# A change to a kernel

A Trainium2 kernel in Tile for eight cores. Each change is traced through the code before it is run; then its result is given, and at the end why.

## The inputs

From the reference program:

~~~python
kernel_name = 'mk_prb_d1_jaxref_r4_a04eaa'
~~~

The reference program's inputs, by name, type and shape, before any split over the cores:

~~~text
L0_attn_hidden_states: bfloat16 [4, 1024, 256]
L0_attn_Wq: bfloat16 [256, 256]
L0_attn_bq: bfloat16 [256]
L0_attn_Wk: bfloat16 [256, 256]
L0_attn_bk: bfloat16 [256]
L0_attn_Wv: bfloat16 [256, 256]
L0_attn_bv: bfloat16 [256]
L0_attn_Wo: bfloat16 [256, 256]
L0_attn_bo: bfloat16 [256]
L0_attn_emb_rel_k: bfloat16 [1, 9, 16]
L0_attn_emb_rel_v: bfloat16 [1, 9, 16]
L0_ffn_gate_w: bfloat16 [256, 8]
L0_ffn_gate_b: bfloat16 [8]
L0_ffn_w1: bfloat16 [8, 256, 1024]
L0_ffn_w3: bfloat16 [8, 256, 1024]
L0_ffn_w2: bfloat16 [8, 1024, 256]
~~~

## The kernel

This version passes the check below.

~~~python
import ml_dtypes
import numpy as np
import concourse.bass as bass
from concourse import bass_isa
import concourse.dve_ops as dve_ops
from concourse import mybir
from concourse.bass import IndirectOffsetOnAxis
from concourse.libnrt import PhysicalAddress, logical_to_physical_core_id
from concourse.replica_groups import get_dma_mask_from_physical
BF = mybir.dt.bfloat16
F32 = mybir.dt.float32
I32 = mybir.dt.int32
U32 = mybir.dt.uint32
ALU = mybir.AluOpType
AF = mybir.ActivationFunctionType
AX = mybir.AxisListType
PSUM = bass.MemoryType.PSUM
LIMIT = 72.0
DRAM = bass.MemoryType.DRAM
ENG = mybir.EngineType
def input_shard_spec():
    return {"L0_attn_hidden_states": (("core_a", "core_b"), None, None)}
def chip_route(node, src, dst):
    ps = logical_to_physical_core_id(src, node)
    pd = logical_to_physical_core_id(dst, node)
    return get_dma_mask_from_physical(ps, pd), PhysicalAddress.from_phys(pd)
def constants():
    p = np.arange(128)
    w = np.arange(136)
    ident = np.eye(128)
    bmask = ((w[None] - p[:, None] >= 0) & (w[None] - p[:, None] <= 8)).astype(float)
    upp = (p[:, None] < p[None]).astype(float)
    ones = np.ones((128, 128))
    selc = np.zeros((128, 32))
    selc[p, p % 16] = 1
    den4 = np.zeros((128, 4))
    den4[32 * np.arange(4) + 16, np.arange(4)] = 1
    hm = np.zeros((128, 2, 4))
    hm[p, (p // 16) % 2, p // 32] = 1
    hg4 = np.zeros((128, 4))
    hg4[p, p // 32] = 1
    sel8 = (p[:, None] // 16 == np.arange(32)[None] % 8).astype(float)
    cb = np.concatenate([ident, bmask, upp, ones, selc, den4, sel8], 1)
    em = np.zeros((2, 128, 8))
    for q in range(4):
        em[0, :, 4 + q] = p <= q
        em[1, :, q] = p >= 124 + q
    mq = 0.25 * np.stack([(p // 16) % 2 == z for z in range(2)], 1)
    cf = np.concatenate([mq, np.tile(512.0 * np.arange(8), (128, 1)), hm.reshape(128, 8), hg4, np.tile(np.arange(512.0), (128, 1))], 1)
    r, c, m = np.arange(16), np.arange(16), np.arange(9)
    c9 = ((c[None, None] - r[None, :, None] + 4) % 16 == m[:, None, None]).astype(float)
    cv = np.zeros((9, 16, 4, 32))
    cv[:, :, :, :16] = c9[:, :, None, :]
    c9 = np.concatenate([c9.reshape(9, 256), cv.reshape(9, 2048)], 1)
    b = ml_dtypes.bfloat16
    return cb.astype(b), em.astype(b), cf.astype(np.float32), c9.astype(b)
def kernel(tc, ins, outs):
    nc = tc.nc
    V, S, G, T, SP = nc.vector, nc.scalar, nc.gpsimd, nc.tensor, nc.sync
    a = {k[8:] if k.startswith("L0_attn_") else k[7:]: v for k, v in ins.items()}
    out = outs[0]
    x = a["hidden_states"]
    cb_np, em_np, cf_np, c9_np = constants()
    cb_d = nc.inline_tensor(cb_np, name="cb_d")
    em_d = nc.inline_tensor(em_np, name="em_d")
    cf_d = nc.inline_tensor(cf_np, name="cf_d")
    c9_d = nc.inline_tensor(c9_np, name="c9_d")
    from contextlib import ExitStack
    with ExitStack() as ctx:
        def pool(name, bufs=1, **k):
            return ctx.enter_context(tc.tile_pool(name=name, bufs=bufs, **k))
        cst = pool("cst")
        dram = pool("dram", space=DRAM)
        wk = pool("wk", bufs=2)
        pp = pool("pp", bufs=6)
        wA = pool("wA", bufs=4)
        wX = pool("wX", bufs=3)
        psS = pool("psS", bufs=3, space=PSUM)
        psO = pool("psO", bufs=1, space=PSUM)
        psM = pool("psM", bufs=1, space=PSUM)
        sched = ExitStack()
        sched.enter_context(tc.manual_schedule())
        def ct(shape, dt=BF, name=None):
            return cst.tile(shape, dt, name=name)
        def mbank(shape, dt=F32, name="mb"):
            return psM.tile(shape, dt, name=name, tag="m")
        def sbank(shape, dt=F32, name="sb"):
            return psS.tile(shape, dt, name=name, tag="s")
        cb = ct([128, 588], name="cb")
        S.dma_start(out=cb[:, 0:128], in_=cb_d[:, 0:128])
        ident, bmask = cb[:, 0:128], cb[:, 128:264]
        upp, ones = cb[:, 264:392], cb[:, 392:520]
        selc, den4, sel8 = cb[:, 520:552], cb[:, 552:556], cb[:, 556:588]
        wq, wk_, wv = (ct([128, 2, 256], name=n) for n in ("wq", "wk_", "wv"))
        def load_w(eng, t, nm):
            eng.dma_start(out=t[:], in_=a[nm][:, :].rearrange("(k p) f -> p k f", p=128))
        pid = SP.partition_id()
        half = SP.snap(pid % 2)
        x_sb = ct([128, 8, 256], name="x_sb")
        SP.dma_start(out=x_sb[:, 0:4, :], in_=x[0, bass.ds(half * 512, 512), :].rearrange("(k p) d -> p k d", p=128))
        SP.dma_start(out=x_sb[:, 5:8, :], in_=x[0, bass.ds(640 - half * 640, 384), :].rearrange("(k p) d -> p k d", p=128))
        SP.dma_start(out=x_sb[:, 4, :], in_=x[0, bass.ds(512 - half * 128, 128), :])
        load_w(S, wq, "Wq")
        cf = ct([128, 534], F32, name="cf")
        bqk = ct([128, 4], name="bqk")
        S.dma_start(out=bqk[:, 0:2], in_=a["bq"][:].rearrange("(g p) -> p g", p=128), allow_slow_non_contiguous=True)
        S.dma_start(out=cf[:, 0:22], in_=cf_d[:, 0:22])
        ek9 = ct([9, 8, 16], name="ek9")
        ekp = a["emb_rel_k"][0, :, :]
        S.dma_start(out=ek9[:], in_=bass.AP(ekp.tensor, ekp.offset, [[16, 9], [0, 8], [1, 16]]))
        c9 = ct([9, 256], name="c9")
        S.dma_start(out=c9[:, 0:256], in_=c9_d[:, 0:256])
        load_w(S, wk_, "Wk")
        S.dma_start(out=bqk[:, 2:4], in_=a["bk"][:].rearrange("(g p) -> p g", p=128), allow_slow_non_contiguous=True)
        load_w(SP, wv, "Wv")
        SP.dma_start(out=cb[:, 128:588], in_=cb_d[:, 128:588])
        emask = ct([128, 8], name="emask")
        SP.dma_start(out=emask[:], in_=em_d[bass.ds(half, 1), :, :].rearrange("o p n -> p (o n)"), allow_slow_non_contiguous=True)
        bvb = ct([128, 256], name="bvb")
        SP.dma_start(out=bvb[:], in_=a["bv"][:].partition_broadcast(128))
        gw = ct([128, 2, 8], name="gw")
        SP.dma_start(out=gw[:], in_=a["gate_w"][:, :].rearrange("(k p) e -> p k e", p=128))
        gbb = ct([128, 8], name="gbb")
        SP.dma_start(out=gbb[:], in_=a["gate_b"][:].partition_broadcast(128))
        SP.dma_start(out=cf[:, 22:534], in_=cf_d[:, 22:534])
        wt = {}
        def load_w13(e, z):
            t = wA.tile([128, 2, 1024], BF, name=("w1t", "w3t")[z])
            SP.dma_start(out=t[:], in_=a[("w1", "w3")[z]][e].rearrange("(k p) f -> p k f", p=128))
            wt[e] = wt.get(e, ()) + (t,)
        def load_w2(e):
            w2t = wA.tile([128, 8, 256], BF, name="w2t")
            SP.dma_start(out=w2t[:], in_=a["w2"][e].rearrange("(k p) f -> p k f", p=128))
            wt[e] = wt[e] + (w2t,)
        load_w13(0, 0)
        load_w13(0, 1)
        rs_d = dram.tile([4, 16, 4, 512], BF, name="rs_d")
        vs = ct([128, 8, 16, 32], name="vs")
        G.memset(vs[:], 0.0)
        G.memset(vs[:, :, :, 16:17], 1.0)
        rsr = [ct([128, 4 + 2048 + 4], name=f"rsr{i}") for i in range(2)]
        for t_ in rsr:
            G.memset(t_[:, 0:4], 0.0)
            G.memset(t_[:, 2052:2056], 0.0)
        hall = ct([128, 4, 8, 512], name="hall")
        hT = [hall[:, i] for i in range(4)]
        y_sb = ct([128, 2, 4, 256], name="y_sb")
        V.memset(hT[0], 0.0)
        wps = sbank([128, 512], name="warm")
        for _ in range(17):
            T.matmul(out=wps[:], lhsT=hT[0][:, 0, 0:128], rhs=hT[0][:, 0, :], start=True, stop=True, skip_group_check=True)
        S.preload_act_table_set("natural_log_exp_and_others")
        epst = ct([128, 1], F32, name="epst")
        V.memset(epst[:], 1e-5)
        st = ct([128, 8, 6], F32, name="st")
        mv = ct([128, 8, 2], F32, name="mv")
        rstd = ct([128, 8], F32, name="rstd")
        lnv = ct([128, 8], F32, name="lnv")
        hi = ct([128, 8, 256], name="hi")
        xT = ct([128, 2, 1024], name="xT")
        def stats(ks):
            for k in ks:
                V.bn_stats(out=st[:, k, :], in_=x_sb[:, k, :])
            for k in ks:
                V.bn_aggr(out=mv[:, k, :], in_=st[:, k, :])
        def rstds(k0, k1):
            S.activation(out=lnv[:, k0:k1], in_=mv[:, k0:k1, 1], func=AF.Ln, bias=epst[:])
            S.activation(out=rstd[:, k0:k1], in_=lnv[:, k0:k1], func=AF.Exp, scale=-0.5)
        def normalise(ks, eng):
            for k in ks:
                eng.tensor_scalar(out=hi[:, k, :], in0=x_sb[:, k, :], scalar1=mv[:, k, 0:1], scalar2=rstd[:, k:k + 1], op0=ALU.subtract, op1=ALU.mult)
        def transposes(ks, src, dst, bank):
            n = len(ks)
            ps = bank([128, 2, n * 128], BF, name="trp")
            for i, k in enumerate(ks):
                for d in range(2):
                    T.transpose(out=ps[:, d, i * 128:(i + 1) * 128], in_=src[:, k, d * 128:(d + 1) * 128], identity=ident)
            k0 = ks[0]
            return ps, (dst[:, :, k0 * 128:(k0 + n) * 128])
        qm = ct([128, 2, 2, 512], name="qm")
        kT = ct([128, 2, 1024], name="kT")
        bqkf = ct([128, 4], F32, name="bqkf")
        bqm = ct([128, 1], F32, name="bqm")
        def proj_q(gg, bank, act=False, c0=0, n=512):
            ps = bank([128, n], name="qps")
            cs = slice(c0, c0 + n)
            for k in range(2):
                T.matmul(out=ps[:], lhsT=wq[:, k, gg * 128:(gg + 1) * 128], rhs=xT[:, k, cs], start=k == 0, stop=k == 1)
            for z in range(2):
                if z and act:
                    return lambda: S.activation(out=qm[:, gg, z, cs], in_=ps[:], func=AF.Identity, bias=bqm[:], scale=cf[:, 1:2])
                else:
                    V.tensor_scalar(out=qm[:, gg, z, cs], in0=ps[:], scalar1=bqkf[:, gg:gg + 1], scalar2=cf[:, z:z + 1], op0=ALU.add, op1=ALU.mult)
        def proj_k(gg, bank, act, c0, n=512):
            ps = bank([128, n], name="kps")
            cs = slice(c0, c0 + n)
            for c in range(0, n, 512):
                for k in range(2):
                    T.matmul(out=ps[:, c:c + 512], lhsT=wk_[:, k, gg * 128:(gg + 1) * 128], rhs=xT[:, k, c0 + c:c0 + c + 512], start=k == 0, stop=k == 1)
            if act:
                S.activation(out=kT[:, gg, cs], in_=ps[:], func=AF.Identity, bias=bqkf[:, 2 + gg:3 + gg])
            else:
                V.tensor_scalar(out=kT[:, gg, cs], in0=ps[:], scalar1=bqkf[:, 2 + gg:3 + gg], scalar2=None, op0=ALU.add)
        def proj_v(ts, bank=mbank):
            ps = bank([128, len(ts), 256], name="vps")
            for i, t in enumerate(ts):
                for k in range(2):
                    T.matmul(out=ps[:, i, :], lhsT=xT[:, k, t * 128:(t + 1) * 128], rhs=wv[:, k, :], start=(i % 2 == 0 and k == 0), stop=k == 1, skip_group_check=True)
            n = len(ts)
            V.tensor_tensor(out=vs[:, ts[0]:ts[0] + n, :, 0:16], in0=ps[:].rearrange("p t (h d) -> p t h d", d=16),
                            in1=bvb[:].rearrange("p (h d) -> p h d", d=16).unsqueeze(1).to_broadcast([128, n, 16, 16]), op=ALU.add)
        e2 = ct([128, 256], name="e2")
        ek = ct([128, 2, 16, 4, 16], name="ek")
        def build_ek():
            ps = mbank([128, 256], name="ekps")
            T.matmul(out=ps[:], lhsT=ek9[:].rearrange("m h d -> m (h d)"), rhs=c9[:, 0:256], start=True, stop=True)
            return lambda: V.tensor_copy(out=e2[:], in_=ps[:])
        def mask_ek(z):
            for g in range(4):
                V.tensor_scalar(out=ek[:, z, :, g, :], in0=e2[:].rearrange("p (r c) -> p r c", c=16), scalar1=cf[:, 10 + 4 * z + g:11 + 4 * z + g], scalar2=None, op0=ALU.mult)
        at_t = {}
        def rel_k(hg, bank=mbank):
            gg, z = hg // 2, hg % 2
            rs = wk.tile([64, 512], BF, name="rs_sb")
            n = 512
            for c0 in range(0, 512, n):
                ps = bank([64, n], name="rsps")
                for r in range(16):
                    T.matmul(out=ps[:, r::16], lhsT=ek[:, z, r].rearrange("p g c -> p (g c)"), rhs=qm[:, gg, z, c0 + r:c0 + n:16], start=r == 0, stop=True, skip_group_check=True)
                V.tensor_copy(out=rs[:, c0:c0 + n], in_=ps[:])
            SP.dma_start(out=rs_d[hg].rearrange("c g i -> g c i"), in_=rs[:])
            s = rs_d[hg]
            SP.dma_start(out=rsr[hg % 2][:, 4:2052], in_=bass.AP(s.tensor, s.offset, [[0, 8], [2048, 16], [1, 2048]]))
        def rel_mask(hg, R=None):
            R = R or rsr[hg % 2]
            at = wk.tile([128, 4, 4, 136], BF, name="at")
            ate = wk.tile([128, 4, 8], BF, name="ate")
            r4 = R[:, 4:2052].rearrange("p (g i) -> p g i", g=4)
            for z, sl in ((0, r4[:, :, 0:4]), (1, r4[:, :, 508:512])):
                V.tensor_tensor(out=ate[:, :, 4 * z:4 * z + 4], in0=sl, in1=emask[:, 4 * z:4 * z + 4].unsqueeze(1).to_broadcast([128, 4, 4]), op=ALU.mult)
            s = R[:, 0:136]
            V.tensor_tensor(out=at[:], in0=bass.AP(s.tensor, s.offset, [list(s.ap[0]), [512, 4], [128, 4], [1, 136]]),
                            in1=bmask.unsqueeze(1).unsqueeze(1).to_broadcast([128, 4, 4, 136]), op=ALU.mult)
            at_t[hg] = (at, ate)
        ek_copy = build_ek()
        stats([0, 1, 2, 3])
        rstds(0, 4)
        stats([5, 6, 7, 4])
        normalise([0, 1, 2, 3], V)
        rstds(4, 8)
        ps, dst = transposes([0, 1, 2, 3], hi, xT, sbank)
        normalise([5, 6, 7, 4], V)
        V.tensor_copy(out=dst, in_=ps[:])
        ps, dst = transposes([4, 5, 6, 7], hi, xT, sbank)
        S.activation(out=dst, in_=ps[:], func=AF.Copy)
        V.tensor_copy(out=bqkf[:], in_=bqk[:])
        V.tensor_tensor(out=bqm[:], in0=bqkf[:, 0:1], in1=cf[:, 1:2], op=ALU.mult)
        ek_copy()
        mask_ek(0)
        q1 = proj_q(0, sbank, True)
        proj_k(0, sbank, True, 512)
        q1()
        rel_k(0, sbank)
        ev9 = ct([9, 16], name="ev9")
        wo = ct([128, 4, 256], name="wo")
        bob = ct([128, 256], name="bob")
        y_d = dram.tile([4096, 256], BF, name="y_d")
        c9v_box = []
        def loads_a():
            c9v_box.append(wk.tile([128, 4, 512], BF, name="sel")[0:9].rearrange("p a b -> p (a b)"))
            SP.dma_start(out=c9v_box[0], in_=c9_d[:, 256:2304])
            SP.dma_start(out=ev9[:], in_=a["emb_rel_v"][0, :, :])
            load_w13(1, 0)
            load_w13(1, 1)
        def loads_a2():
            load_w2(0)
            load_w2(1)
            SP.dma_start(out=bob[:], in_=a["bo"][:].partition_broadcast(128))
            for e in (2, 3):
                load_w13(e, 0)
                load_w13(e, 1)
                load_w2(e)
        def loads_b():
            for g in range(4):
                for gg in range(2):
                    SP.dma_start(out=wo[32 * g:32 * g + 16, 2 * gg:2 * gg + 2, :],
                                 in_=a["Wo"][128 * gg + 32 * g:128 * gg + 32 * g + 32, :].rearrange("(z d) f -> d z f", d=16))
        ev2 = ct([128, 256], name="ev2")
        evt = ct([128, 16, 4, 32], name="evt")
        def build_ev():
            c9v = c9v_box[0]
            ps = mbank([128, 256], name="evps")
            for r in range(16):
                T.matmul(out=ps[:, r * 16:(r + 1) * 16], lhsT=c9v[:, r * 128:(r + 1) * 128], rhs=ev9[:], start=r == 0, stop=True, skip_group_check=True)
            V.tensor_copy(out=ev2[:], in_=ps[:])
            for g in range(4):
                V.tensor_scalar(out=evt[:, :, g, 0:16], in0=ev2[:].rearrange("p (r d) -> p r d", d=16), scalar1=cf[:, 18 + g:19 + g], scalar2=None, op0=ALU.mult)
        iot = cf[:, 22:534]
        xr = ct([128, 4, 256], F32, name="xr")
        x32 = xr
        lo = ct([128, 4, 256], name="lo")
        lT = ct([128, 2, 512], name="lT")
        lg = ct([128, 4, 8], F32, name="lg")
        cw = ct([128, 4, 2], F32, name="cw")
        pm = ct([128, 4, 8], F32, name="pm")
        ixu = ct([128, 2, 4], U32, name="ixu")
        msk = ct([128, 4, 8], F32, name="msk")
        mskb = ct([128, 4, 8], name="mskb")
        oh = ct([128, 2, 4, 8], F32, name="oh")
        posb = ct([128, 5, 8], F32, name="posb")
        def gate_lo():
            for k in range(4):
                G.tensor_scalar(out=x32[:, k, :], in0=x_sb[:, k, :], scalar1=mv[:, k, 0:1], scalar2=rstd[:, k:k + 1], op0=ALU.subtract, op1=ALU.mult)
            for k in range(4):
                G.tensor_tensor(out=lo[:, k, :], in0=x32[:, k, :], in1=hi[:, k, :], op=ALU.subtract)
        def gate_tr():
            ps, dst = transposes([0, 1, 2, 3], lo, lT, mbank)
            V.tensor_copy(out=dst, in_=ps[:])
        def gate_logits():
            lgp = mbank([128, 4, 8], name="lgp")
            for tt in range(4):
                n = 0
                for src in (xT, lT):
                    for k in range(2):
                        T.matmul(out=lgp[:, tt, :], lhsT=src[:, k, tt * 128:(tt + 1) * 128], rhs=gw[:, k, :], start=(tt == 0 and n == 0), stop=n == 3, skip_group_check=True)
                        n += 1
            V.tensor_tensor(out=lg[:], in0=lgp[:], in1=gbb[:].unsqueeze(1).to_broadcast([128, 4, 8]), op=ALU.add)
            mx = ct([128, 4, 8], F32, name="mx")
            mi = ct([128, 4, 8], U32, name="mi")
            for tt in range(4):
                V.max(out=mx[:, tt, :], in_=lg[:, tt, :])
            for tt in range(4):
                V.max_index(out=mi[:, tt, :], in_max=mx[:, tt, :], in_values=lg[:, tt, :])
            mif = ct([128, 4, 2], F32, name="mif")
            V.tensor_copy(out=mif[:], in_=mi[:, :, 0:2])
            for z in range(2):
                V.tensor_tensor(out=oh[:, z], in0=iot[:, 0:8].unsqueeze(1).to_broadcast([128, 4, 8]), in1=mif[:, :, z:z + 1].to_broadcast([128, 4, 8]), op=ALU.is_equal)
            V.tensor_tensor(out=msk[:], in0=oh[:, 0], in1=oh[:, 1], op=ALU.add)
            V.tensor_copy(out=mskb[:], in_=msk[:])
            dl = ct([128, 4], F32, name="dl")
            V.tensor_tensor(out=dl[:], in0=mx[:, :, 1], in1=mx[:, :, 0], op=ALU.subtract)
            ed = ct([128, 4], F32, name="ed")
            e1 = ct([128, 4], F32, name="e1")
            def late():
                S.activation(out=ed[:], in_=dl[:], func=AF.Exp)
                V.tensor_scalar(out=e1[:], in0=ed[:], scalar1=1.0, scalar2=None, op0=ALU.add)
                V.reciprocal(out=cw[:, :, 0], in_=e1[:])
                V.tensor_tensor(out=cw[:, :, 1], in0=cw[:, :, 0], in1=ed[:], op=ALU.mult)
            return late
        cni = ct([1, 5, 8], I32, name="cni")
        def gate_pos():
            pos = mbank([128, 5, 8], name="pos")
            for tt in range(5):
                for t2 in range(min(tt, 3) + 1):
                    T.matmul(out=pos[:, tt, :], lhsT=upp if t2 == tt else ones, rhs=mskb[:, t2, :], start=(tt == 0 and t2 == 0), stop=t2 == min(tt, 3), skip_group_check=True)
            V.tensor_copy(out=posb[:], in_=pos[:])
            cn = ct([1, 5, 8], F32, name="cn")
            V.tensor_scalar(out=cn[:, 0, :], in0=posb[0:1, 4, :], scalar1=1.0, scalar2=None, op0=ALU.max)
            for z, th in ((1, 128.5), (2, 256.5)):
                for zz, lo_, hi_ in ((z, 1.0, 256.0), (z + 2, 2.0, 128.0)):
                    V.tensor_scalar(out=cn[:, zz, :], in0=posb[0:1, 4, :], scalar1=th, scalar2=hi_ - lo_, op0=ALU.is_gt, op1=ALU.mult)
                    V.tensor_scalar(out=cn[:, zz, :], in0=cn[:, zz, :], scalar1=lo_, scalar2=None, op0=ALU.add)
            V.tensor_copy(out=cni[:], in_=cn[:])
            V.tensor_scalar(out=pm[:], in0=posb[:, 0:4, :], scalar1=1.0, scalar2=None, op0=ALU.add)
            V.tensor_tensor(out=pm[:], in0=pm[:], in1=msk[:], op=ALU.mult)
            V.tensor_scalar(out=pm[:], in0=pm[:], scalar1=-1.0, scalar2=None, op0=ALU.add)
        def gate_index():
            ixf = ct([128, 2, 4], F32, name="ixf")
            tmp8 = ct([128, 2, 4, 8], F32, name="tmp8")
            pe5 = ct([128, 4, 8], F32, name="pe5")
            V.tensor_tensor(out=pe5[:], in0=posb[:, 0:4, :], in1=cf[:, 2:10].unsqueeze(1).to_broadcast([128, 4, 8]), op=ALU.add)
            for z in range(2):
                V.tensor_tensor(out=tmp8[:, z], in0=pe5[:], in1=oh[:, z], op=ALU.mult)
            V.tensor_reduce(out=ixf[:], in_=tmp8[:], axis=AX.X, op=ALU.add)
            V.tensor_copy(out=ixu[:], in_=ixf[:])
        sr = {}
        def load_counts(nm, z):
            e, et = {"pe": (T, ENG.PE), "act": (S, ENG.Activation), "dve": (V, ENG.DVE)}[nm]
            _, vals = nc.values_load_multi_w_load_instructions(cni[0:1, z + 2 if nm == "pe" and z else z, :], engines=[et], min_val=1, max_val=512, skip_runtime_bounds_check_because="n is clamped to [1, 512] on DVE")
            for i0 in (0, 4):
                regs = [e.shape_register(z * 8 + i0 + i) for i in range(4)]
                e.move_shape(regs, [[(1, vals[i0 + i])] for i in range(4)])
                for i in range(4):
                    sr[nm, z, i0 + i] = regs[i]
        xgt, selt = {}, {}
        def gather(e):
            dv = sr["dve", 0, e]
            sel = wk.tile([128, 4, 512], BF, name="sel")
            for tt in range(4):
                V.tensor_scalar(out=sel[:, tt, :].shape_from_register(dv), in0=iot.shape_from_register(dv), scalar1=pm[:, tt, e:e + 1], scalar2=None, op0=ALU.is_equal)
            xg = wX.tile([128, 2, 512], BF, name="xg")
            xgt[e] = xg
            selt[e] = sel
        class Gather:
            def __init__(self, e):
                self.e = e
            def fill(self):
                e = self.e
                dp, dv = sr["pe", 0, e], sr["dve", 0, e]
                ps = sbank([128, 2, 512], name="gps")
                for k in range(2):
                    for tt in range(4):
                        T.matmul(out=ps[:, k, :].shape_from_register(dp), lhsT=hi[:, tt, k * 128:(k + 1) * 128], rhs=selt[e][:, tt, :].shape_from_register(dp), start=tt == 0, stop=tt == 3)
                for k in range(2):
                    V.tensor_copy(out=xgt[e][:, k, :].shape_from_register(dv), in_=ps[:, k, :].shape_from_register(dv))
                if e % 4 < 2:
                    gather(e + 2)
            def act(self):
                pass
            def post(self, mid):
                for f in mid:
                    f()
        class FFN:
            def __init__(self, e, f2):
                self.e, self.f2 = e, f2
            def fill(self):
                dp = sr["pe", 0, self.e]
                w1t, w3t = wt[self.e][:2]
                self.p2 = []
                for ft in (2 * self.f2, 2 * self.f2 + 1):
                    p2 = sbank([128, 2, 512], name="hps")
                    for z, w in enumerate((w1t, w3t)):
                        for k in range(2):
                            T.matmul(out=p2[:, z, :].shape_from_register(dp), lhsT=w[:, k, ft * 128:(ft + 1) * 128], rhs=xgt[self.e][:, k, :].shape_from_register(dp), start=k == 0, stop=k == 1)
                    self.p2.append(p2)
            def act(self):
                da, dv = sr["act", 0, self.e], sr["dve", 0, self.e]
                for i, p2 in enumerate(self.p2):
                    sl = wk.tile([128, 512], BF, name="sl")
                    S.activation(out=sl[:].shape_from_register(da), in_=p2[:, 0, :].shape_from_register(da), func=AF.Silu)
                    V.custom_op(dve_ops.TENSOR_MUL_SAT, out=hT[self.e % 4][:, 2 * self.f2 + i, :].shape_from_register(dv), in0=p2[:, 1, :].shape_from_register(dv),
                                in1=sl[:].shape_from_register(dv), s0=3.38e38, s1=-3.38e38)
            def post(self, mid):
                for f in mid:
                    f()
        pend = []
        yT = [lo[:].rearrange("p (k a) d -> p k (a d)", k=2), lT[:]]
        def y_piece(e, p):
            h, w2t = hT[e % 4], wt[e][2]
            if p < 2:
                dp = sr["pe", 0, e]
                ps = mbank([128, 512], name="yps")
                for ft in range(8):
                    T.matmul(out=ps[:].shape_from_register(dp), lhsT=w2t[:, ft, p * 128:(p + 1) * 128], rhs=h[:, ft, :].shape_from_register(dp), start=ft == 0, stop=ft == 7)
                def evac():
                    V.tensor_copy(out=yT[e % 2][:, p, :].shape_from_register(sr["dve", 0, e]), in_=ps[:].shape_from_register(sr["dve", 0, e]))
                    if p == 1 and e < 4:
                        load_w2(e + 4)
                pend.append(evac)
                return
            ps = mbank([128, 4, 256], BF, name="ytp")
            zs = (0, 1, 2, 2)
            for s_ in range(4):
                for k in range(2):
                    o, i = ps[:, s_, k * 128:(k + 1) * 128], ident
                    if s_:
                        o, i = (v.shape_from_register(sr["pe", zs[s_], e]) for v in (o, i))
                    T.matmul(out=o, lhsT=yT[e % 2][:, k, s_ * 128:(s_ + 1) * 128], rhs=i, start=True, stop=True, is_transpose=True)
            def evac():
                for s_ in range(4):
                    o, i = y_sb[:, e % 2, s_, :], ps[:, s_, :]
                    if s_:
                        o, i = (v.shape_from_register(sr["dve", zs[s_], e]) for v in (o, i))
                    V.tensor_copy(out=o, in_=i)
                SP.dma_start(out=y_d[e * 512:(e + 1) * 512, :].rearrange("(s p) d -> p s d", p=128), in_=y_sb[:, e % 2])
            pend.append(evac)
        aT = ct([128, 4, 512], name="aT")
        O_t, pb_t, us_t, on_t = {}, {}, {}, {}
        def win(t):
            w0, w1 = max(0, 128 * t - 4), min(512, 128 * t + 132)
            return w0, w1, w0 - (128 * t - 4)
        def prob_window(hg, t, Ps):
            if t <= 4 and hg not in pb_t:
                pb_t[hg] = (wk.tile([128, 4, 4, 136], BF, name="pb"), wk.tile([128, 4, 8], BF, name="pbe"))
            for u in range(2):
                P = Ps[u]
                gs = slice(2 * u, 2 * u + 2)
                E = V
                if t < 4:
                    w0, w1, o = win(t)
                    n = w1 - w0
                    V.tensor_tensor(out=pb_t[hg][0][:, gs, t, o:o + n], in0=P[:, :, w0:w1], in1=bmask[:, o:o + n].unsqueeze(1).to_broadcast([128, 2, n]), op=ALU.mult)
                elif t == 4:
                    for zz in range(2):
                        V.tensor_tensor(out=pb_t[hg][1][:, gs, 4 * zz:4 * zz + 4], in0=P[:, :, 508 * zz:508 * zz + 4],
                                        in1=emask[:, 4 * zz:4 * zz + 4].unsqueeze(1).to_broadcast([128, 2, 4]), op=ALU.mult)
        class Attn:
            def __init__(self, hg, t, first, last):
                self.hg, self.t, self.first, self.last = hg, t, first, last
                self.pre, self.mid, self.end = [], [], []
            def fill(self):
                hg, t = self.hg, self.t
                gg, z = hg // 2, hg % 2
                self.S = [sbank([128, 2, 512], name="s_ps") for _ in range(2)]
                for _ in range(1):
                    T.matmul(out=self.S[0][:, 0, :], lhsT=ident, rhs=qm[:, gg, z, :], start=True, stop=True, skip_group_check=True)
                if t <= 4:
                    at, ate = at_t[hg]
                    for g in range(4):
                        bank = self.S[g // 2][:, g % 2, :]
                        if t < 4:
                            w0, w1, o = win(t)
                            T.matmul(out=bank[:, w0:w1], lhsT=ident, rhs=at[:, g, t, o:o + w1 - w0], start=True, stop=False, skip_group_check=True)
                        else:
                            T.matmul(out=bank[:, 0:4], lhsT=ident, rhs=ate[:, g, 0:4], start=True, stop=False, skip_group_check=True)
                            T.matmul(out=bank[:, 508:512], lhsT=ident, rhs=ate[:, g, 4:8], start=False, stop=False, skip_group_check=True)
                for g in range(4):
                    T.matmul(out=self.S[g // 2][:, g % 2, :], lhsT=kT[32 * g:32 * g + 32, gg, t * 128:(t + 1) * 128], rhs=qm[32 * g:32 * g + 32, gg, z, :],
                             start=t > 4, stop=True, tile_position=(32 * g, 0), skip_group_check=True)
            def act(self):
                hg, t = self.hg, self.t
                self.P = []
                for u in range(2):
                    P = pp.tile([128, 2, 512], BF, name="P", tag="P")
                    S.activation(out=P[:], in_=self.S[u][:], func=AF.Exp)
                    self.P.append(P)
            def post(self, mid):
                hg, t = self.hg, self.t
                gg, z = hg // 2, hg % 2
                prob_window(hg, t, self.P)
                for f in mid:
                    f()
                if self.first:
                    O_t[hg] = psO.tile([128, 512], F32, name="O", tag="o")
                O = O_t[hg]
                if self.last and hg:
                    relv_mm(hg)
                for g in range(4):
                    T.matmul(out=O[32 * g:32 * g + 32, :], lhsT=vs[:, t, 8 * gg + 2 * g + z, :], rhs=self.P[g // 2][:, g % 2, :],
                             start=self.first, stop=self.last, tile_position=(0, 32 * g), skip_group_check=True)
                if self.last:
                    on = wk.tile([128, 512], BF, name="on")
                    V.tensor_copy(out=on[:], in_=O[:])
                    on_t[hg] = on
        def u_mm(hg):
            ups = mbank([128, 512], name="ups")
            pb, pbe = pb_t[hg]
            for t in range(5):
                pieces = [(*win(t), pb)] if t < 4 else [(0, 4, 0, pbe), (508, 512, 4, pbe)]
                for w0, w1, o, src in pieces:
                    for g in range(4):
                        rhs = src[:, g, t, o:o + w1 - w0] if t < 4 else src[:, g, o:o + 4]
                        T.matmul(out=ups[32 * g:32 * g + 32, w0:w1], lhsT=selc, rhs=rhs, start=t == 0, stop=True, tile_position=(0, 32 * g), skip_group_check=True)
            us = wk.tile([128, 512], BF, name="us")
            V.tensor_copy(out=us[:], in_=ups[:])
            us_t[hg] = us
        def relv_mm(hg):
            O, us = O_t[hg], us_t[hg]
            for r in range(16):
                T.matmul(out=O[:, r::16], lhsT=evt[:, r].rearrange("p g d -> p (g d)"), rhs=us[:, r::16], start=False, stop=True, skip_group_check=True)
        def relv_late(hg):
            rv, us = mbank([128, 512], name="rv"), us_t[hg]
            for r in range(16):
                T.matmul(out=rv[:, r::16], lhsT=evt[:, r].rearrange("p g d -> p (g d)"), rhs=us[:, r::16], start=r == 0, stop=True, skip_group_check=True)
            V.tensor_tensor(out=on_t[hg][:], in0=on_t[hg][:], in1=rv[:], op=ALU.add)
        rx_t = {}
        def finish_a(hg):
            dn = mbank([128, 4, 4], name="dn")
            for k in range(4):
                T.matmul(out=dn[:, k, :], lhsT=on_t[hg][:, k * 128:(k + 1) * 128], rhs=den4, start=k == 0, stop=True, skip_group_check=True)
            rec = wk.tile([128, 16], F32, name="rec")
            V.reciprocal(out=rec[:], in_=dn[:].rearrange("p k g -> p (k g)"))
            rx = wk.tile([128, 4, 128], BF, name="rx")
            V.tensor_copy(out=rx[:].rearrange("p k (g d) -> p (k g) d", d=32), in_=rec[:].unsqueeze(2).to_broadcast([128, 16, 32]))
            rx_t[hg] = rx
        def finish_b(hg, bank=mbank, dst=None):
            rb = bank([128, 512], name="rb")
            for k in range(4):
                T.matmul(out=rb[:, k * 128:(k + 1) * 128], lhsT=rx_t[hg][:, k, :], rhs=ident, start=k == 0, stop=True, skip_group_check=True)
            V.tensor_tensor(out=aT[:, hg, :] if dst is None else dst, in0=on_t[hg][:], in1=rb[:], op=ALU.mult)
        def wo_first(k):
            ps = mbank([128, 256], name="wops")
            for hg in range(3):
                T.matmul(out=ps[:], lhsT=aT[:, hg, k * 128:(k + 1) * 128], rhs=wo[:, hg, :], start=hg == 0, stop=hg == 2)
            V.tensor_tensor(out=xr[:, k, :], in0=ps[:], in1=xr[:, k, :], op=ALU.add)
        def xr_init():
            for k in range(4):
                G.tensor_tensor(out=xr[:, k, :], in0=x_sb[:, k, :], in1=bob[:], op=ALU.add)
        yg = [lo, lT[:].rearrange("p k (a d) -> p (k a) d", d=256)]
        def combine_gather():
            for tt in range(4):
                for z in range(2):
                    G.indirect_dma_start(out=yg[z][:, tt, :], out_offset=None, in_=y_d[:, :], in_offset=IndirectOffsetOnAxis(ap=ixu[:, z, tt:tt + 1], axis=0))
        def combine_add(tts):
            for tt in tts:
                for z in range(2):
                    V.scalar_tensor_tensor(out=xr[:, tt, :], in0=yg[z][:, tt, :], scalar=cw[:, tt, z:z + 1], in1=xr[:, tt, :], op0=ALU.mult, op1=ALU.add)
        orders = [[5, 6, 7, 0, 1, 2, 3, 4]] + [list(range(8))] * 3
        steps = []
        for hg in range(4):
            for i, t in enumerate(orders[hg]):
                steps.append(Attn(hg, t, i == 0, i == 7))
        box = {}
        fl = {}
        def put(n, where, f, *args):
            fl.setdefault((n, where), []).append(lambda: f(*args))
        spare = hall[:, 2:4].rearrange("p e f n -> p (e f n)")
        r3 = ct([128, 3], name="r3")
        flag = ct([1, 1], I32, name="flag")
        def guard_sq(z):
            sq = spare[:, 2048 * z:2048 * z + 2048]
            src = qm[:].rearrange("p g z n -> p (g z n)") if z == 0 else kT[:].rearrange("p g n -> p (g n)")
            V.tensor_tensor(out=sq, in0=src, in1=src, op=ALU.mult)
            if z == 0:
                V.memset(r3[:], 0.0)
                e2s = ct([9, 16], F32, name="e2s")
                V.tensor_tensor(out=e2s[:], in0=ek9[:, 0, :], in1=ek9[:, 0, :], op=ALU.mult)
                e1s = ct([9, 1], F32, name="e1s")
                V.tensor_reduce(out=e1s[:], in_=e2s[:], axis=AX.X, op=ALU.add)
                V.tensor_copy(out=r3[0:9, 2:3], in_=e1s[:])
        def guard_norm(z):
            ps = mbank([128, 512], name="nps")
            sq = spare[:, 2048 * z:2048 * z + 2048].rearrange("p (g n) -> p g n", n=512)
            for gg in range(2):
                for h in range(2):
                    c = gg if z == 0 else 2 * gg + h
                    T.matmul(out=ps[32 * c:32 * c + 32, :], lhsT=sel8, rhs=sq[:, 2 * gg + h, :], start=z == 1 or h == 0, stop=z == 1 or h == 1, tile_position=(0, 32 * c), skip_group_check=True)
            rows = 64 if z == 0 else 128
            V.tensor_reduce(out=r3[0:rows, z:z + 1], in_=ps[0:rows, :], axis=AX.X, op=ALU.max)
        def guard_flag():
            ps = mbank([1, 3, 128], name="fps")
            for j in range(3):
                T.matmul(out=ps[:, j, :], lhsT=r3[:, j:j + 1], rhs=ident, start=j == 0, stop=True, skip_group_check=True)
            m3 = ct([1, 3], F32, name="m3")
            V.tensor_reduce(out=m3[:], in_=ps[:], axis=AX.X, op=ALU.max)
            bd = ct([1, 1], F32, name="bd")
            V.tensor_tensor(out=bd[:], in0=m3[:, 1:2], in1=m3[:, 2:3], op=ALU.add)
            V.tensor_tensor(out=bd[:], in0=bd[:], in1=m3[:, 0:1], op=ALU.mult)
            V.tensor_scalar(out=bd[:], in0=bd[:], scalar1=LIMIT * LIMIT / 2, scalar2=-1.0, op0=ALU.is_le, op1=ALU.mult)
            V.tensor_scalar(out=flag[:], in0=bd[:], scalar1=1.0, scalar2=None, op0=ALU.add)
        def guard_load():
            box["unsafe"] = nc.values_load(flag[0:1, 0:1], min_val=0, max_val=1, skip_runtime_bounds_check_because="the flag is 0 or 1")
        put(22, "end", guard_sq, 0)
        put(23, "pre", guard_norm, 0)
        put(23, "end", guard_sq, 1)
        put(24, "pre", guard_norm, 1)
        put(25, "pre", guard_flag)
        put(29, "pre", guard_load)
        put(0, "pre", gate_lo)
        put(2, "end", lambda: G.memset(evt[:], 0.0))
        put(0, "pre", loads_a)
        put(0, "pre", proj_v, [4, 5, 6, 7], sbank)
        put(1, "pre", rel_mask, 0)
        put(1, "pre", proj_k, 0, mbank, False, 0)
        put(1, "end", mask_ek, 1)
        put(2, "pre", rel_k, 1)
        put(2, "end", proj_v, [0, 1, 2, 3], sbank)
        put(2, "end", loads_a2)
        put(3, "pre", proj_q, 1, mbank)
        put(4, "pre", proj_k, 1, sbank, False, 0, 1024)
        put(4, "end", gate_tr)
        put(4, "end", rel_mask, 1)
        put(5, "pre", lambda: box.update(late=gate_logits()))
        put(6, "end", gate_pos)
        put(7, "pre", load_counts, "dve", 0)
        put(7, "pre", build_ev)
        put(7, "end", lambda: box["late"]())
        put(8, "end", u_mm, 0)
        put(8, "end", gather, 0)
        put(8, "end", load_counts, "pe", 0)
        put(8, "end", load_counts, "act", 0)
        put(9, "pre", gather, 1)
        put(9, "end", relv_late, 0)
        put(10, "end", finish_a, 0)
        put(13, "pre", finish_b, 0)
        put(11, "pre", rel_k, 2)
        put(10, "end", lambda: G.memset(y_sb[:], 0.0))
        put(10, "end", load_counts, "pe", 1)
        put(10, "end", load_counts, "dve", 1)
        put(11, "end", load_counts, "pe", 2)
        put(11, "end", load_counts, "dve", 2)
        put(12, "end", gate_index)
        put(12, "end", lambda: G.memset(wo[:], 0.0))
        put(12, "end", xr_init)
        put(13, "end", loads_b)
        put(14, "end", rel_mask, 2)
        for hg in (1, 2, 3):
            put(8 * hg + 6, "pre", u_mm, hg)
            if hg < 3:
                put(8 * hg + 9, "pre", finish_a, hg)
                put(8 * hg + (11 if hg == 1 else 10), "pre", finish_b, hg)
        put(10, "pre", Gather(0).fill)
        put(10, "end", Gather(1).fill)
        put(16, "pre", Gather(4).fill)
        put(16, "end", Gather(5).fill)
        for e in range(8):
            for p in range(3):
                put((e + 1, p + 1) if e % 4 < 3 else (12 if e == 3 else 18) + p, "end", y_piece, e, p)
        put(15, "end", gather, 4)
        put(15, "end", gather, 5)
        put(17, "end", rel_k, 3)
        put(21, "end", rel_mask, 3)
        put(21, "end", combine_gather)
        for k in range(4):
            put(27 + k // 2, ("pre", "end")[k % 2], wo_first, k)
        put(27, "end", combine_add, [0, 1])
        put(28, "end", combine_add, [2, 3])
        items = []
        for n, st_ in enumerate(steps):
            items.append((n, st_))
            if n in (11, 17):
                c = 0 if n == 11 else 4
                for e in range(c, c + 4):
                    items += [((e, f), FFN(e, f)) for f in range(4)]
                    if e < c + 2:
                        items.append((None, Gather(e + 2)))
        items[0][1].fill()
        prev = None
        for i, (n, it) in enumerate(items):
            it.act()
            for f in pend:
                f()
            pend.clear()
            if i + 1 < len(items):
                items[i + 1][1].fill()
            for f in fl.get((n, "pre"), ()):
                f()
            mid = fl.get((n, "mid"), ())
            if prev is not None:
                prev.post(mid)
            else:
                for f in mid:
                    f()
            for f in fl.get((n, "end"), ()):
                f()
            prev = it
            if isinstance(it, FFN) and it.e < 4 and it.f2 == 3:
                load_w13(it.e + 4, 0)
                load_w13(it.e + 4, 1)
        prev.post(())
        mine = hi[:, 4:8]
        every = hall[:, 0:2].rearrange("p e f n -> p (e f n)").rearrange("p (r k d) -> p r k d", r=8, k=4)
        finish_a(3)
        finish_b(3)
        wp = sbank([128, 4, 256], name="wp")
        for k in range(4):
            T.matmul(out=wp[:, k, :], lhsT=aT[:, 3, k * 128:(k + 1) * 128], rhs=wo[:, 3, :], start=k % 2 == 0, stop=True, skip_group_check=True)
        for k2 in range(2):
            V.tensor_tensor(out=mine[:, 2 * k2:2 * k2 + 2, :], in0=wp[:, 2 * k2:2 * k2 + 2, :], in1=xr[:, 2 * k2:2 * k2 + 2, :], op=ALU.add)
        sched.close()
        with tc.If(box["unsafe"]):
            def cut(a, n):
                return spare[:, a:a + n]
            qf, kf = cut(0, 512), cut(512, 1024)
            vf = cut(1536, 1024).rearrange("p (t g d) -> p t g d", g=4, d=32)
            ekf = cut(2560, 1024).rearrange("p (r c) -> p r c", c=64)
            nm0 = cut(3584, 2048)
            nm1 = cut(5632, 2048)
            def fb_scores(t):
                S2 = [sbank([128, 2, 512], name="s_ps") for _ in range(2)]
                at, ate = at_t["f"]
                for g in range(4):
                    bank = S2[g // 2][:, g % 2, :]
                    if t < 4:
                        w0, w1, o = win(t)
                        T.matmul(out=bank[:, w0:w1], lhsT=ident, rhs=at[:, g, t, o:o + w1 - w0], start=True, stop=False, skip_group_check=True)
                    elif t == 4:
                        T.matmul(out=bank[:, 0:4], lhsT=ident, rhs=ate[:, g, 0:4], start=True, stop=False, skip_group_check=True)
                        T.matmul(out=bank[:, 508:512], lhsT=ident, rhs=ate[:, g, 4:8], start=False, stop=False, skip_group_check=True)
                    T.matmul(out=bank, lhsT=kf[32 * g:32 * g + 32, t * 128:(t + 1) * 128], rhs=qf[32 * g:32 * g + 32, :],
                             start=t > 4, stop=True, tile_position=(32 * g, 0), skip_group_check=True)
                return S2
            with tc.For_i(0, 2, 1) as gi, tc.For_i(0, 2, 1) as zi:
                V.tensor_copy(out=qf, in_=qm[:, bass.ds(gi, 1), bass.ds(zi, 1), :].rearrange("p a b n -> p (a b n)"))
                V.tensor_copy(out=kf, in_=kT[:, bass.ds(gi, 1), :].rearrange("p a n -> p (a n)"))
                vz = vs[:].rearrange("p t (a g z) d -> p t a g z d", a=2, z=2)
                for t in range(8):
                    V.tensor_copy(out=vf[:, t], in_=vz[:, t, bass.ds(gi, 1), :, bass.ds(zi, 1), :].rearrange("p a g z d -> p (a g z) d"))
                V.tensor_copy(out=ekf, in_=ek[:, bass.ds(zi, 1)].rearrange("p a r g c -> p (a r) (g c)"))
                ps = mbank([64, 512], name="rsps")
                for r in range(16):
                    T.matmul(out=ps[:, r::16], lhsT=ekf[:, r], rhs=qf[:, r::16], start=r == 0, stop=True, skip_group_check=True)
                rs = wk.tile([64, 512], BF, name="rs_sb")
                V.tensor_copy(out=rs[:], in_=ps[:])
                SP.dma_start(out=rs_d[0].rearrange("c g i -> g c i"), in_=rs[:])
                sd = rs_d[0]
                SP.dma_start(out=rsr[0][:, 4:2052], in_=bass.AP(sd.tensor, sd.offset, [[0, 8], [2048, 16], [1, 2048]]))
                rel_mask("f", rsr[0])
                for t in range(8):
                    S2 = fb_scores(t)
                    for u in range(2):
                        mu = nm0[:, 1024 * u:1024 * u + 1024].rearrange("p (g n) -> p g n", n=512)
                        if t:
                            V.tensor_tensor(out=mu, in0=S2[u][:], in1=mu, op=ALU.max)
                        else:
                            V.tensor_copy(out=mu, in_=S2[u][:])
                G.partition_all_reduce(nm1, nm0, 128, bass_isa.ReduceOp.max)
                O_t["f"] = psO.tile([128, 512], F32, name="O", tag="o")
                for t in range(8):
                    S2 = fb_scores(t)
                    Ps = []
                    for u in range(2):
                        P = pp.tile([128, 2, 512], BF, name="P", tag="P")
                        for g in range(2):
                            df = pp.tile([128, 512], F32, name="df", tag="P")
                            V.tensor_tensor(out=df[:], in0=S2[u][:, g, :], in1=nm1[:, (2 * u + g) * 512:(2 * u + g) * 512 + 512], op=ALU.subtract)
                            S.activation(out=P[:, g, :], in_=df[:], func=AF.Exp)
                        Ps.append(P)
                    prob_window("f", t, Ps)
                    for g in range(4):
                        T.matmul(out=O_t["f"][32 * g:32 * g + 32, :], lhsT=vf[:, t, g, :], rhs=Ps[g // 2][:, g % 2, :],
                                 start=t == 0, stop=t == 7, tile_position=(0, 32 * g), skip_group_check=True)
                u_mm("f")
                relv_mm("f")
                on_t["f"] = wk.tile([128, 512], BF, name="on")
                V.tensor_copy(out=on_t["f"][:], in_=O_t["f"][:])
                finish_a("f")
                aTv = aT[:].rearrange("p (a b) n -> p a b n", b=2)
                finish_b("f", mbank, aTv[:, bass.ds(gi, 1), bass.ds(zi, 1), :].rearrange("p a b n -> p (a b n)"))
                del pb_t["f"]
            xr_init()
            combine_add([0, 1, 2, 3])
            for k in range(4):
                wps = mbank([128, 256], name="wops")
                for hg in range(4):
                    T.matmul(out=wps[:], lhsT=aT[:, hg, k * 128:(k + 1) * 128], rhs=wo[:, hg, :], start=hg == 0, stop=hg == 3)
                V.tensor_tensor(out=mine[:, k, :], in0=wps[:], in1=xr[:, k, :], op=ALU.add)
        of = out[:, :, :].rearrange("b l d -> (b l) d").rearrange("(r k p) d -> r p k d", r=8, p=128)
        with tc.collective(replica_groups=[list(range(8))], shared_outs=[every], sems=7) as cc:
            for arm in tc.SwitchCoreId(engines=[ENG.Pool, ENG.SP, ENG.Activation], n=256):
                rank = arm.logical % 8
                node = arm.node_id_4
                base = arm.logical % 128 - rank
                if rank == 0:
                    SP.dma_start(out=of[0], in_=mine)
                    cc.wait_entry_barrier(synchronizes=[every])
                    for r in range(1, 8):
                        n = chip_route(node, base + r, base)[0].bit_count()
                        cc.wait_inc(cc.sems[r - 1], n, acquire=[every[:, r]])
                        (SP if r % 2 else S).dma_start(out=of[r], in_=every[:, r])
                else:
                    mask, pa = chip_route(node, base + rank, base)
                    cc.remote_dma(every[:, rank], mine, remote_sem=cc.sems[rank - 1], pid=pa.pnc, routing_id=pa.rid, dma_engine_mask=mask)
~~~

## The check

Each version is built for the chip and then run in the instruction-level simulator with its race detector on. The run must end, and the outputs must be finite and agree with the reference within bounds. A version can fail by a data race, a semaphore race, a deadlock, NaN or inf, wrong values, a read of memory that it has not written, or a refusal by the build. The simulator fills memory that was never written with NaN and refuses most reads of bytes that still belong to an earlier tile. Tile gives a tile its slot at its first write; tiles of one tag take their slots in the order in which the code first writes them, while other ready work may be reordered; a deadlock over slots is found when the kernel is built.

## Change 1, to the kernel above

~~~diff
--- before.py
+++ after.py
@@ -675,7 +675,7 @@
         put(13, "end", loads_b)
         put(14, "end", rel_mask, 2)
         for hg in (1, 2, 3):
-            put(8 * hg + 6, "pre", u_mm, hg)
+            put(8 * hg + (6 if hg < 3 else 5), "pre", u_mm, hg)
             if hg < 3:
                 put(8 * hg + 9, "pre", finish_a, hg)
                 put(8 * hg + (11 if hg == 1 else 10), "pre", finish_b, hg)
~~~

### Trace

1. The diff has one hunk. It changes the step key at which `u_mm` is queued for hg = 3: `put(8 * hg + (6 if hg < 3 else 5), "pre", u_mm, hg)`. For hg = 1 and 2 the keys stay 14 and 22; for hg = 3 the key goes from 30 to 29. The code touched is `u_mm(3)`: the PSUM tile `ups` (tag "m", one buffer), the pool `wk` tile `us`, and reads of `pb_t[3]`, that is `pb` [128,4,4,136] and `pbe` [128,4,8].

2. The main loop fixes the order. For each item it runs `it.act()`, drains `pend`, runs `items[i + 1][1].fill()`, then the "pre" list of n, then `prev.post(mid)`, then the "end" list. So "pre" of step n runs before the post of step n-1, and the last post finished by then is that of step n-2. Steps 24 to 31 are consecutive items, since FFN and Gather items follow only n = 11 and 17.

3. The writers of `pb` and `pbe` are in `prob_window`, called only from `Attn.post` for these heads. For t < 4 it writes `pb_t[hg][0][:, gs, t, o:o + n]`; for t == 4 it writes `pb_t[hg][1][:, gs, 4 * zz:4 * zz + 4]`, and nothing else writes `pbe`. With `list(range(8))` for hg = 3, step 24 + t handles key tile t, so t = 3 is step 27 and t = 4 is step 28.

4. Which posts precede the unchanged calls? hg = 1: "pre" of 14 follows the post of 12, which is t = 4, so all five windows exist. hg = 2: "pre" of 22 follows the post of 20, again t = 4. hg = 0: `put(8, "end", u_mm, 0)` follows the post of step 7, where its order [5,6,7,0,1,2,3,4] has t = 4. Each of these is complete, the first two with no step to spare.

5. Now hg = 3 at "pre" of 29. Iteration 28 ran the post of 27 (t = 3), so `pb` windows 0 to 3 are in place. Iteration 29 runs act of 29, fill of 30, then `guard_load`, then `u_mm`. The post of 28, with `prob_window(3, 4, ...)`, comes afterwards. Is `pbe` written earlier some other way? `pb_t[hg] = (wk.tile(...), wk.tile(...))` is executed at t = 0, so the Python name exists and no KeyError arises, but that call writes nothing.

6. `u_mm` loops `for t in range(5)`. Trips t = 0 and t = 3 read `pb`, which has been written. Trip t = 4 takes `[(0, 4, 0, pbe), (508, 512, 4, pbe)]` and issues eight matmuls with `rhs=src[:, g, o:o + 4]`, over all 8 columns of each g. Those reads stand in the code ahead of the first write of this `pbe` tile.

7. Could a dependency turn this round? Tile's tracking builds read-after-write edges from the access history in trace order; here the history holds no write, so the later multiply can only be ordered after the read. `sched` with `tc.manual_schedule()` is open, which offers no line that moves the post ahead. The read therefore stays before the write.

8. What do those bytes hold? `wk` has two buffers, and `pbe` of heads 0 and 2 likely share one slot and heads 1 and 3 the other. A tile gets its slot at its first write, which has not occurred; the only candidate contents are those of head 1's earlier tile. The values would be finite, but the simulator refuses bytes that still belong to an earlier tile. Whether the builder itself rejects the unslotted read is not shown in the printed lines.

9. Remaining places: `ups` at 29 takes tag "m" after `wo_first` of steps 27 and 28, whose bank is evacuated by the add in the same function. `us` is read by `relv_mm(3)` in the post of step 31, still later than the copy. `finish_a(3)` comes after the loop. None of these is upset by the earlier call.

10. Weighing: the early read of `pbe` is certain on every schedule and precedes any comparison of outputs. If it were tolerated, the stale edge probabilities would give wrong rel-v sums for head group 3, but that would be met later. The forecast is a failure by reading a tile that has not yet been written.

Verdict before the run: it reads memory that it has not written, or goes out of bounds (chance of passing: 3 in 100).

### Result

The version read memory that it had not written, or went out of bounds.

~~~text
concourse.bass_interp.WorkerFailure: Worker process crashed during simulation: 1 (exit code 1), 2 (exit code 1), 3 (exit code 1), 4 (exit code 1), 5 (exit code 1), 6 (exit code 1), 7 (exit code 1), 8 (exit code 1)
Worker 1 raised RuntimeError: Attempt to read data for sbuf tensor pbe_2449 (id: 259) accessed memory that's potentially conflicting with
- pbe_831 (line 474, id: 112)
(The other workers' errors are in this exception's `raised`, and on stderr.)
~~~

## Trying a fix

Steps 5, 6 and 8 found this fault: pbe_2449 is head 3's unwritten edge tile, and pbe_831 (line 474) is likely head 1's, in the same slot. The call must keep step 29 but follow the post of step 28; "end" supplies that.

~~~diff
--- before.py
+++ after.py
@@ -676,5 +676,5 @@
         put(14, "end", rel_mask, 2)
         for hg in (1, 2, 3):
-            put(8 * hg + (6 if hg < 3 else 5), "pre", u_mm, hg)
+            put(8 * hg + (6 if hg < 3 else 5), "pre" if hg < 3 else "end", u_mm, hg)
             if hg < 3:
                 put(8 * hg + 9, "pre", finish_a, hg)
~~~

At "end" of 29 the post of 28 has run prob_window(3, 4, ...), so all that u_mm(3) reads of pb and pbe is written before the reads, and the call still precedes iteration 30. No tile is added. The bank of tag "m" was last used by wo_first(3) at "end" of 28 and is evacuated there, and us is written before relv_mm(3). A new slot cycle is unlikely because the m tiles keep their order. Chance of passing: 96 in 100.

The patched version passed the check.

The run confirms that `"end"` of 29 puts the calls in a legal order; the patched version was not run on a chip. The patch cures the fault: the reads of `pbe` now stand after its writes and so wait for them, which they need. `u_mm(3)` still stands ahead of the act of step 30 and the fill of step 31. Given up is only its place before the post of 28. The calls for hg = 1 and 2 need no mending. That the earlier tile is head 1's stays likely.

## Why change 1 failed

The rule that decides the case is that the bytes an instruction reads of a tile must, for most reads, have been written as that tile's own by instructions that stand before it in traced order; here even the tile's first write came after the read. It follows from the dependencies being drawn from the access history, which cannot supply a write that comes later. Before the change, "pre" of step 30 protected the read, since the post of 28 had run in iteration 29.

A chip would be harmed too: by the code, the matmuls take whatever the slot holds, so the edge columns of `ups` and then head group 3's relative-value term get another tile's numbers. The size of the error was not run.

The trace in hindsight. Step 6 decided it, resting on step 2's loop order and step 5's placing of the post of 28 after `u_mm`; these steps hold. Step 8 left open whether the builder rejects the read; the result settles that the kernel builds and the simulator refuses the read. Its pairing of heads 1 and 3 in one slot rests on two-buffer rotation, and the message gives no head, so that stays likely. Step 10's wrong rel-v sums would be a consequence of the same read, not a second fault, and in the patched version the outputs agree with the reference.

To carry over. When a consumer is moved to an earlier step of a software-pipelined loop, list what each "pre", post and "end" has written by then, and check that the last piece it reads, here the t = 4 edge tile, is already among them.
